# A change to a kernel

A Trainium2 kernel in Tile. Each change is traced through the code before it is run; then its result is given, and at the end why.

## The inputs

From the reference program:

~~~python
kernel_name = 'mk_flamingo_gated_d1_seqx_r4_439fe1'
~~~

The reference program's inputs, by name, type and shape:

~~~text
x: float32 [8, 256, 512]
ctx_2048: float32 [8, 256, 512]
g_xattn: float32 [1]
g_ffn: float32 [1]
L0_xattn_Wq: float32 [1024, 512]
L0_xattn_Wk: float32 [512, 128]
L0_xattn_Wv: float32 [512, 128]
L0_xattn_Wsk: float32 [512, 128]
L0_xattn_Wsv: float32 [512, 128]
L0_xattn_Wo: float32 [512, 512]
L0_ffn_w_router: float32 [512, 128]
L0_ffn_w_gate: float32 [512, 2048]
L0_ffn_w_up: float32 [512, 2048]
L0_ffn_w_down: float32 [256, 512]
L0_ffn_amplitudes: float32 [128, 8, 2]
L0_ffn_expert_scale: float32 [128]
L0_ffn_shared_w_gate: float32 [512, 512]
L0_ffn_shared_w_up: float32 [512, 512]
L0_ffn_shared_w_down: float32 [512, 512]
~~~

## The kernel

This version passes the check below. Lines that stand in the diff are not repeated here, as marked.

~~~python
from contextlib import ExitStack
import concourse.bass as bass
import concourse.tile as tile
from concourse import mybir
from concourse._compat import with_exitstack
from concourse.masks import make_identity
F32 = mybir.dt.float32
I32 = mybir.dt.int32
AF = mybir.ActivationFunctionType
ALU = mybir.AluOpType
AX = mybir.AxisListType
P = 128
B, T, HID = 8, 256, 512
NT = T // P
NC = HID // P
H, HK, D = 32, 8, 16
G = H // HK
NPAIR = HK // 2
Q = 32
NB = T // Q
NW = 3
WIN = 64
COLS = NW * 2 * Q
NK, I = 8, 256
NK2 = NK // 2
E, TOPK = 128, 4
SI = 512
NSI = SI // P
LN_EPS, EPS = 1e-5, 1e-8
MASKED = 1e32
@with_exitstack
def gated_block(
    ctx: ExitStack,
    tc: tile.TileContext,
    x: bass.AP,
    context_t: bass.AP,
    g_xattn: bass.AP,
    g_ffn: bass.AP,
    wq: bass.AP,
    wk: bass.AP,
    wv: bass.AP,
    wsk: bass.AP,
    wsv: bass.AP,
    wo: bass.AP,
    w_router: bass.AP,
    w_gate: bass.AP,
    w_up: bass.AP,
    w_down: bass.AP,
    amplitudes: bass.AP,
    expert_scale: bass.AP,
    sw_gate: bass.AP,
    sw_up: bass.AP,
    sw_down: bass.AP,
    out: bass.AP,
):
    nc = tc.nc
    const = ctx.enter_context(tc.tile_pool(name="const", bufs=1))
    one = ctx.enter_context(tc.tile_pool(name="one", bufs=1))
    two = ctx.enter_context(tc.tile_pool(name="two", bufs=2))
# ... lines 60 to 115 stand in the diff
    nc.vector.tensor_scalar(
        odd_i, rows_i, D, D.bit_length() - 1, op0=ALU.bitwise_and, op1=ALU.logical_shift_right
    )
    kmask = const.tile([P, 2], F32, tag="kmask", name="kmask")
    nc.vector.tensor_copy(kmask[:, 1:2], odd_i)
    nc.vector.tensor_scalar(
        kmask[:, 0:1], kmask[:, 1:2], -1.0, 1.0, op0=ALU.mult, op1=ALU.add
    )
    dist = const.tile([P, NW * Q], F32, tag="dist", name="dist")
    slope = const.tile([P, 1], F32, tag="slope", name="slope")
    for g in range(G):
        d = dist[g * Q : (g + 1) * Q, :]
        nc.gpsimd.iota(
            d, pattern=[[-1, NW * Q]], base=WIN, channel_multiplier=1,
            allow_small_or_imprecise_dtypes=True,
        )
        nc.gpsimd.affine_select(
            out=d, in_=d, compare_op=ALU.is_ge, fill=MASKED, base=WIN,
            pattern=[[-1, NW * Q]], channel_multiplier=1,
        )
        nc.gpsimd.affine_select(
            out=d, in_=d, compare_op=ALU.is_ge, fill=MASKED, base=-1,
            pattern=[[1, NW * Q]], channel_multiplier=-1,
        )
        nc.gpsimd.memset(slope[g * Q : (g + 1) * Q, :], 2.0 ** (-8.0 * g / H))
# ... lines 141 to 209 stand in the diff
                nc.tensor.matmul(
                    pk[:, s, :], lhsT=w_sb[:, c, :], rhs=src[:, c, :],
                    start=(c == 0), stop=(c == NC - 1),
                )
        for par in range(2):
            for s in range(2):
                nc.scalar.activation(
                    kT[:, par, :, s, :], pk[:, s, :].rearrange("p (b k) -> p b k", k=Q),
# ... lines 218 to 224 stand in the diff
                g = 2 * g2 + j
                for c in range(2 * NC):
                    nc.tensor.matmul(
                        pq[:, j, :], lhsT=wq_sb[:, c, g * P : (g + 1) * P],
# ... lines 229 to 272 stand in the diff
            pr = three.tile([P, NPAIR, COLS], F32, tag="pr", name=f"pr_{n}")
            nmax = small.tile([P, NPAIR], F32, tag="nmax", name=f"nm_{n}")
            den = small.tile([P, NPAIR], F32, tag="den", name=f"dn_{n}")
# ... lines 276 to 282 stand in the diff
                )
                nc.scalar.activation(
                    pr[:, p, lo:], pr[:, p, lo:], AF.Exp,
                    bias=nmax[:, p : p + 1], scale=-1.0, accum_out=den[:, p : p + 1],
                )
            probs[u], dens[u] = pr, den
        def divide(u):
            par, qb = u
            lo = first_col(qb)
            rden = small.tile([P, NPAIR], F32, tag="rden", name=f"rd_{b}_{par}_{qb}")
            nc.vector.reciprocal(rden, dens.pop(u))
            for p in range(NPAIR):
                nc.gpsimd.tensor_scalar(
                    probs[u][:, p, lo:], probs[u][:, p, lo:], rden[:, p : p + 1], 1.0,
                    op0=ALU.mult, op1=ALU.mult,
                )
# ... lines 299 to 458 stand in the diff
                gate = ps_gu.tile([P, 2 * I], F32, tag="gu", name=f"gu_{n}_0")
                up = None
                for name in ("wg", "wu"):
                    w_sb = wgu[name, i]
                    if name == "wu":
                        up = ps_gu.tile([P, 2 * I], F32, tag="gu", name=f"gu_{n}_1")
                    for c in range(NC):
                        nc.tensor.matmul(
                            gate if up is None else up, lhsT=hT[:, c, t * P : (t + 1) * P],
                            rhs=w_sb[:, c, :], start=(c == 0), stop=(c == NC - 1),
                        )
                    if name == "wg":
                        if late is not None:
                            late()
                            late = None
                        yield 3.5
                th = two.tile([P, 2 * I], F32, tag="th", name=f"th_{n}")
                nc.scalar.activation(th, gate, AF.Tanh, scale=0.5)
                nc.vector.scalar_tensor_tensor(
                    out=th, in0=th, scalar=1.0, in1=gate, op0=ALU.add, op1=ALU.mult
                )
                def late(t=t, k2=k2, th=th, up=up):
# ... lines 481 to 487 stand in the diff
                            nc.vector.scalar_tensor_tensor(
                                out=mixed[t], in0=part, scalar=cf, in1=mixed[t],
# ... lines 490 to 544 stand in the diff
    "L0_ffn_w_router", "L0_ffn_w_gate", "L0_ffn_w_up", "L0_ffn_w_down",
    "L0_ffn_amplitudes", "L0_ffn_expert_scale",
    "L0_ffn_shared_w_gate", "L0_ffn_shared_w_up", "L0_ffn_shared_w_down",
]
def kernel(**inputs):
    import numpy as np
    import concourse.bacc as bacc
    from concourse.bass_utils import run_bass_kernel_spmd
    nc = bacc.Bacc("TRN2", target_bir_lowering=False, num_devices=1)
    arrays, args = {}, []
    for name in _INS:
# ... lines 556 to 563 stand in the diff
        arrays[f"in_{name}"] = a
        args.append(
            nc.dram_tensor(f"in_{name}", a.shape, mybir.dt.from_np(a.dtype), kind="ExternalInput").ap()
        )
    args.append(nc.dram_tensor("out_0", (B, T, HID), F32, kind="ExternalOutput").ap())
    with tile.TileContext(nc) as tc:
        gated_block(tc, *args)
    r = run_bass_kernel_spmd(nc, [arrays], core_ids=[0])
    return r.results[0]["out_0"]
~~~

## The check

Each version is built for the chip and then run in the instruction-level simulator with its race detector on. The run must end, and the outputs must be finite and agree with the reference within bounds. A version can fail by a data race, a semaphore race, a deadlock, NaN or inf, wrong values, a read of memory that it has not written, or a refusal by the build. The simulator fills memory that was never written with NaN and refuses most reads of bytes that still belong to an earlier tile. Tile gives a tile its slot at its first write; tiles of one tag take their slots in the order in which the code first writes them, while other ready work may be reordered; a deadlock over slots is found when the kernel is built.

## Change 1, to the kernel above

~~~diff
--- before.py
+++ after.py
@@ -60,56 +60,60 @@
     three = ctx.enter_context(tc.tile_pool(name="three", bufs=3))
     small = ctx.enter_context(tc.tile_pool(name="small", bufs=4))
     PS = bass.MemoryType.PSUM
-    ps_gen = ctx.enter_context(tc.tile_pool(name="ps_gen", bufs=5, space=PS))
+    ps_gen = ctx.enter_context(tc.tile_pool(name="ps_gen", bufs=6, space=PS))
     ps_gu = ctx.enter_context(tc.tile_pool(name="ps_gu", bufs=2, space=PS))
-    ps_av = ctx.enter_context(tc.tile_pool(name="ps_av", bufs=1, space=PS))
+    loaded = {}
     def load(b):
         xt = three.tile([P, NT, HID], F32, tag="x", name=f"x_{b}")
-        ctT = two.tile([P, NC, T], F32, tag="aT", name=f"ctT_{b}", bufs=3)
+        ctT = one.tile([P, NC, T], F32, tag="ctT", name=f"ctT_{b}")
         nc.sync.dma_start(xt, x[b].rearrange("(t p) d -> p t d", p=P))
         nc.sync.dma_start(ctT, context_t[b].rearrange("(c p) t -> p c t", p=P))
-        return xt, ctT
-    loaded = {0: load(0)}
+        loaded[b] = xt, ctT
     def weight(src, rows, cols, name, eng):
         t = const.tile([P, rows // P, cols], F32, tag=name, name=name)
         eng.dma_start(t, src.rearrange("(c p) n -> p c n", p=P))
         return t
+    load(0)
     wsk_sb = weight(wsk, HID, HK * D, "wsk", nc.scalar)
     wk_sb = weight(wk, HID, HK * D, "wk", nc.scalar)
+    wq_sb = const.tile([P, 2 * NC, HID], F32, tag="wq", name="wq")
+    for half, eng in enumerate((nc.scalar, nc.sync)):
+        eng.dma_start(
+            wq_sb[:, half * NC : (half + 1) * NC, :],
+            wq[half * HID : (half + 1) * HID].rearrange("(c p) n -> p c n", p=P),
+        )
     wsv_sb = weight(wsv, HID, HK * D, "wsv", nc.scalar)
-    wv_sb = weight(wv, HID, HK * D, "wv", nc.scalar)
-    wq_sb = weight(wq, 2 * HID, HID, "wq", nc.scalar)
-    gates = const.tile([P, 2], F32, tag="gates", name="gates")
-    nc.sync.dma_start(gates[:, 0:1], g_xattn.partition_broadcast(P))
-    nc.sync.dma_start(gates[:, 1:2], g_ffn.partition_broadcast(P))
-    amp = const.tile([E, NK, 2], F32, tag="amp", name="amp")
-    nc.sync.dma_start(amp, amplitudes)
-    escale = const.tile([E, 1], F32, tag="escale", name="escale")
-    nc.sync.dma_start(escale, expert_scale.rearrange("(e o) -> e o", o=1))
-    wo_sb = const.tile([P, 2, 2, HID], F32, tag="wo", name="wo")
-    wo_v = wo.rearrange("(a e par r) n -> e par r a n", a=2, e=2, par=2)
-    for e in range(2):
-        for par in range(2):
-            nc.scalar.dma_start(wo_sb[e * 64 : (e + 1) * 64, par], wo_v[e, par])
-    wr_sb = weight(w_router, HID, E, "wr", nc.sync)
-    sg_sb = weight(sw_gate, HID, SI, "sg", nc.sync)
-    su_sb = weight(sw_up, HID, SI, "su", nc.sync)
-    wgu = {}
-    def load_gu(i):
-        k2 = i % NK2
-        for name, src in (("wg", w_gate), ("wu", w_up)):
-            t = two.tile([P, NC, 2 * I], F32, tag=name, name=f"{name}_{i}")
-            nc.sync.dma_start(
-                t, src.rearrange("(c p) n -> p c n", p=P)[:, :, k2 * 2 * I : (k2 + 1) * 2 * I]
-            )
-            wgu[name, i] = t
-    load_gu(0)
-    wd_sb = weight(w_down, I, HID, "wd", nc.sync)
-    sd_sb = weight(sw_down, SI, HID, "sd", nc.sync)
+    wv_sb = weight(wv, HID, HK * D, "wv", nc.sync)
     ident = const.tile([P, P], F32, tag="ident", name="ident")
     make_identity(nc, ident)
     neghalf = const.tile([P, NT], F32, tag="neghalf", name="neghalf")
     nc.gpsimd.memset(neghalf, -0.5)
+    def norm(xt, tiles, name):
+        n = len(tiles)
+        stats = small.tile([P, NT, 6], F32, tag="stats", name=f"st_{name}")
+        mv = small.tile([P, NT, 2], F32, tag="mv", name=f"mv_{name}")
+        for j, t in enumerate(tiles):
+            nc.vector.bn_stats(stats[:, j, :], xt[:, t, :])
+            nc.vector.bn_aggr(mv[:, j, :], stats[:, j, :])
+        veps = small.tile([P, NT], F32, tag="veps", name=f"ve_{name}")
+        nc.vector.tensor_scalar(veps[:, :n], mv[:, :n, 1], LN_EPS, None, op0=ALU.add)
+        rstd = small.tile([P, NT], F32, tag="rstd", name=f"rs_{name}")
+        nc.gpsimd.tensor_tensor(rstd[:, :n], veps[:, :n], neghalf[:, :n], ALU.pow)
+        xns = []
+        for j, t in enumerate(tiles):
+            xn = two.tile([P, HID], F32, tag="xn", name=f"xn_{name}_{t}")
+            nc.vector.tensor_scalar(
+                xn, xt[:, t, :], mv[:, j, 0:1], rstd[:, j : j + 1],
+                op0=ALU.subtract, op1=ALU.mult,
+            )
+            xns.append(xn)
+        return xns
+    def transposed(dst, src, t, name):
+        pt = ps_gen.tile([P, NC, P], F32, tag="gen", name=f"tr_{name}_{t}")
+        for c in range(NC):
+            nc.tensor.transpose(pt[:, c, :], src[:, c * P : (c + 1) * P], ident)
+        nc.scalar.copy(dst[:, :, t * P : (t + 1) * P], pt)
+    first_normed = norm(loaded[0][0], range(NT), "a0")
     rows_i = const.tile([P, 1], I32, tag="rows_i", name="rows_i")
     nc.gpsimd.iota(rows_i, pattern=[[0, 1]], base=0, channel_multiplier=1)
     odd_i = const.tile([P, 1], I32, tag="odd_i", name="odd_i")
@@ -141,69 +145,71 @@
     nbias = const.tile([P, HK, NW, 2, Q], F32, tag="nbias", name="nbias")
     for kv in range(HK):
         for s in range(2):
-            nc.vector.tensor_scalar(
+            nc.gpsimd.tensor_scalar(
                 nbias[:, kv, :, s, :], dist.rearrange("p (w k) -> p w k", k=Q),
                 slope, 2.0 ** (-8.0 * G * kv / H), op0=ALU.mult, op1=ALU.mult,
             )
-    vbd = const.tile([P, P // Q, NT * 2, NPAIR, G, D], F32, tag="vbd", name="vbd")
-    nc.gpsimd.memset(vbd.rearrange("p a b c g d -> p (a b c g d)"), 0.0)
+    vpad = const.tile([P, NT * 2, (2 * HK + 1) * D], F32, tag="vpad", name="vpad")
+    nc.gpsimd.memset(vpad.rearrange("p a n -> p (a n)"), 0.0)
+    vbd = const.tile([P, P // Q, NT * 2, HK, 2 * D], F32, tag="vbd", name="vbd")
+    gates = const.tile([P, 2], F32, tag="gates", name="gates")
     tg = const.tile([P, 2], F32, tag="tg", name="tg")
-    nc.scalar.activation(tg, gates, AF.Tanh)
-    psq = const.tile([E, NK, 2], F32, tag="psq", name="psq")
-    nc.vector.tensor_mul(psq, amp, amp)
+    wo_sb = const.tile([P, 2, 2, HID], F32, tag="wo", name="wo")
     mix = const.tile([E, NK], F32, tag="mix", name="mix")
-    nc.vector.tensor_add(mix, psq[:, :, 0], psq[:, :, 1])
-    msum = const.tile([E, 1], F32, tag="msum", name="msum")
-    nc.vector.tensor_reduce(msum, mix, AX.X, ALU.add)
-    nc.vector.tensor_scalar(msum, msum, EPS, None, op0=ALU.add)
-    mrec = const.tile([E, 1], F32, tag="mrec", name="mrec")
-    nc.vector.reciprocal(mrec, msum)
-    nc.vector.tensor_scalar(mix, mix, mrec, escale, op0=ALU.mult, op1=ALU.mult)
-    nc.vector.tensor_scalar(mix, mix, 0.5, None, op0=ALU.mult)
-    def norm(xt, name):
-        stats = small.tile([P, NT, 6], F32, tag="stats", name=f"st_{name}")
-        mv = small.tile([P, NT, 2], F32, tag="mv", name=f"mv_{name}")
-        for t in range(NT):
-            nc.vector.bn_stats(stats[:, t, :], xt[:, t, :])
-            nc.vector.bn_aggr(mv[:, t, :], stats[:, t, :])
-        veps = small.tile([P, NT], F32, tag="veps", name=f"ve_{name}")
-        nc.vector.tensor_scalar(veps, mv[:, :, 1], LN_EPS, None, op0=ALU.add)
-        rstd = small.tile([P, NT], F32, tag="rstd", name=f"rs_{name}")
-        nc.gpsimd.tensor_tensor(rstd, veps, neghalf, ALU.pow)
-        xns = []
-        for t in range(NT):
-            xn = two.tile([P, HID], F32, tag="xn", name=f"xn_{name}_{t}")
-            nc.vector.tensor_scalar(
-                xn, xt[:, t, :], mv[:, t, 0:1], rstd[:, t : t + 1],
-                op0=ALU.subtract, op1=ALU.mult,
+    later = {}
+    def other_weights():
+        nc.sync.dma_start(gates[:, 0:1], g_xattn.partition_broadcast(P))
+        nc.sync.dma_start(gates[:, 1:2], g_ffn.partition_broadcast(P))
+        wo_v = wo.rearrange("(c kg r) n -> c r kg n", c=4, kg=4)
+        for c in range(4):
+            nc.sync.dma_start(
+                wo_sb[c * 32 : (c + 1) * 32].rearrange("r kh gp n -> r (kh gp) n"), wo_v[c]
             )
-            xns.append(xn)
-        return xns
-    def transposed(dst, src, t, name):
-        pt = ps_gen.tile([P, NC, P], F32, tag="gen", name=f"tr_{name}_{t}")
-        for c in range(NC):
-            nc.tensor.transpose(pt[:, c, :], src[:, c * P : (c + 1) * P], ident)
-        nc.scalar.copy(dst[:, :, t * P : (t + 1) * P], pt)
-    normed = {}
-    def attention(b):
+        amp = const.tile([E, NK, 2], F32, tag="amp", name="amp")
+        nc.sync.dma_start(amp, amplitudes)
+        escale = const.tile([E, 1], F32, tag="escale", name="escale")
+        nc.sync.dma_start(escale, expert_scale.rearrange("(e o) -> e o", o=1))
+        later["wr"] = weight(w_router, HID, E, "wr", nc.sync)
+        load_gu(0)
+        load_gu(1)
+        later["wd"] = weight(w_down, I, HID, "wd", nc.sync)
+        later["sd"] = weight(sw_down, SI, HID, "sd", nc.sync)
+        return amp, escale
+    def coefficients(amp, escale):
+        nc.scalar.activation(tg, gates, AF.Tanh)
+        psq = const.tile([E, NK, 2], F32, tag="psq", name="psq")
+        nc.gpsimd.tensor_tensor(psq, amp, amp, ALU.mult)
+        nc.gpsimd.tensor_tensor(mix, psq[:, :, 0], psq[:, :, 1], ALU.add)
+        msum = const.tile([E, 1], F32, tag="msum", name="msum")
+        nc.vector.tensor_reduce(msum, mix, AX.X, ALU.add)
+        nc.vector.tensor_scalar(msum, msum, EPS, None, op0=ALU.add)
+        mrec = const.tile([E, 1], F32, tag="mrec", name="mrec")
+        nc.vector.reciprocal(mrec, msum)
+        nc.vector.tensor_scalar(mix, mix, mrec, escale, op0=ALU.mult, op1=ALU.mult)
+        nc.vector.tensor_scalar(mix, mix, 0.5, None, op0=ALU.mult)
+    wgu = {}
+    PIECES = NK2 + 1
+    def load_gu(i):
+        if i >= B * PIECES:
+            return
+        k2 = i % PIECES
+        for name, routed, shared in (("wg", w_gate, sw_gate), ("wu", w_up, sw_up)):
+            t = two.tile([P, NC, 2 * I], F32, tag=name, name=f"{name}_{i}")
+            src = routed[:, k2 * 2 * I : (k2 + 1) * 2 * I] if k2 < NK2 else shared
+            nc.sync.dma_start(t, src.rearrange("(c p) n -> p c n", p=P))
+            wgu[name, i] = t
+    projected = {}
+    def project(b):
+        if b > 0:
+            load(b)
         xt, ctT = loaded[b]
-        xns = normed.pop(b) if b in normed else norm(xt, f"a{b}")
-        xnT = two.tile([P, NC, T], F32, tag="aT", name=f"xnT_{b}", bufs=3)
+        xns = first_normed if b == 0 else norm(xt, range(NT), f"a{b}")
+        yield 1.0
+        xnT = two.tile([P, NC, T], F32, tag="xo", name=f"xnT_{b}")
         for t in range(NT):
             transposed(xnT, xns[t], t, f"x{b}")
-            yield 1.0
-        pv = ps_gen.tile([P, NT, 2, HK * D], F32, tag="gen", name=f"pv_{b}")
-        for t in range(NT):
-            for s, (w_sb, src) in enumerate(((wsv_sb, ctT), (wv_sb, xnT))):
-                for c in range(NC):
-                    nc.tensor.matmul(
-                        pv[:, t, s, :], lhsT=src[:, c, t * P : (t + 1) * P], rhs=w_sb[:, c, :],
-                        start=(c == 0), stop=(c == NC - 1),
-                    )
-        v_sb = one.tile([P, 2, NT * 2, NPAIR * D], F32, tag="v", name=f"v_{b}")
-        nc.scalar.copy(v_sb, pv.rearrange("p t s (e n) -> p e (t s) n", e=2))
-        yield 3.5
-        kT = one.tile([P, 2, NB, 2, Q], F32, tag="kT", name=f"kT_{b}")
+            yield 0.5
+        kT = two.tile([P, 2, NB, 2, Q], F32, tag="kT", name=f"kT_{b}")
         pk = ps_gen.tile([P, 2, T], F32, tag="gen", name=f"pk_{b}")
         for s, (w_sb, src) in enumerate(((wsk_sb, ctT), (wk_sb, xnT))):
             for c in range(NC):
@@ -218,7 +224,7 @@
                     AF.Copy, scale=kmask[:, par : par + 1],
                 )
         yield 3.5
-        qT = one.tile([P, NB, G, Q], F32, tag="qT", name=f"qT_{b}")
+        qT = two.tile([P, NB, G, Q], F32, tag="qT", name=f"qT_{b}")
         for g2 in range(G // 2):
             pq = ps_gen.tile([P, 2, T], F32, tag="gen", name=f"pq_{b}_{g2}")
             for j in range(2):
@@ -229,44 +235,68 @@
                         rhs=(ctT if c < NC else xnT)[:, c % NC, :],
                         start=(c == 0), stop=(c == 2 * NC - 1),
                     )
+                if j == 0:
+                    yield 3.5
             for j in range(2):
                 nc.vector.tensor_scalar(
                     qT[:, :, 2 * g2 + j, :], pq[:, j, :].rearrange("p (b q) -> p b q", q=Q),
                     -0.25, None, op0=ALU.mult,
                 )
-            yield 7.0
-        oT = two.tile([P, 2, 2, T], F32, tag="aT", name=f"oT_{b}", bufs=3)
-        if b + 1 < B:
-            loaded[b + 1] = load(b + 1)
-        pt = one.tile([P, NB, NPAIR, COLS], F32, tag="pt", name=f"pt_{b}")
-        units = [(par, qb) for par in range(2) for qb in range(NB)]
-        probs, dens, avs = {}, {}, {}
-        def spread(par):
-            for qd in range(P // Q):
-                for g in range(G):
-                    nc.sync.dma_start(
-                        vbd[g * Q : (g + 1) * Q, qd, :, :, g].rearrange("p u c d -> p (u c) d"),
-                        v_sb[qd * Q : (qd + 1) * Q, par].rearrange("p u (c d) -> p (u c) d", d=D),
+            yield 3.5
+        pv = ps_gen.tile([P, NT, 2, HK * D], F32, tag="gen", name=f"pv_{b}")
+        for t in range(NT):
+            for s, (w_sb, src) in enumerate(((wsv_sb, ctT), (wv_sb, xnT))):
+                for c in range(NC):
+                    nc.tensor.matmul(
+                        pv[:, t, s, :], lhsT=src[:, c, t * P : (t + 1) * P], rhs=w_sb[:, c, :],
+                        start=(c == 0), stop=(c == NC - 1),
                     )
+        nc.scalar.copy(
+            vpad[:, :, D:].rearrange("p a (k r) -> p a k r", r=2 * D)[:, :, :, :D],
+            pv.rearrange("p t s (k d) -> p (t s) k d", d=D),
+        )
+        projected[b] = kT, qT
+        yield 3.5
+    QT = NB // NT
+    def attention(b):
+        xt, _ = loaded[b]
+        kT, qT = projected.pop(b)
+        pt = one.tile([P, QT, 2, NPAIR, COLS], F32, tag="pt", name=f"pt_{b}")
+        oT = two.tile([P, 2, 2, T], F32, tag="xo", name=f"oT_{b}")
+        units = [
+            (par, qb)
+            for t in range(NT)
+            for par in range(2)
+            for qb in range(t * QT, (t + 1) * QT)
+        ]
+        probs, dens = {}, {}
+        for qd in range(P // Q):
+            for g in range(G):
+                at = D * (1 - g % 2)
+                nc.sync.dma_start(
+                    vbd[g * Q : (g + 1) * Q, qd].rearrange("p a k r -> p a (k r)"),
+                    vpad[qd * Q : (qd + 1) * Q, :, at : at + 2 * HK * D],
+                )
         def first_col(qb):
             return max(0, NW - 1 - qb) * 2 * Q
-        def score(u):
-            par, qb = u
-            first = max(0, qb - NW + 1)
-            lo = first_col(qb)
-            n = f"{b}_{par}_{qb}"
-            scs = []
-            for p in range(NPAIR):
-                rows = slice(32 * p, 32 * (p + 1))
-                sc = ps_gen.tile([P, COLS], F32, tag="gen", name=f"sc_{n}_{p}")
-                nc.tensor.matmul(
-                    sc[:, lo:], lhsT=qT[rows, qb].rearrange("p g q -> p (g q)"),
-                    rhs=kT[rows, par, first : qb + 1].rearrange("p b s k -> p (b s k)"),
-                    start=True, stop=True,
-                )
-                scs.append(sc)
+        def score(us):
+            n = f"{b}_{us[0][0]}_{us[0][1]}"
+            scs = [
+                ps_gen.tile([P, 2, COLS], F32, tag="gen", name=f"sc_{n}_{p}")
+                for p in range(NPAIR)
+            ]
+            for j, (par, qb) in enumerate(us):
+                first = max(0, qb - NW + 1)
+                for p in range(NPAIR):
+                    rows = slice(32 * p, 32 * (p + 1))
+                    nc.tensor.matmul(
+                        scs[p][:, j, first_col(qb) :],
+                        lhsT=qT[rows, qb].rearrange("p g q -> p (g q)"),
+                        rhs=kT[rows, par, first : qb + 1].rearrange("p b s k -> p (b s k)"),
+                        start=True, stop=True,
+                    )
             return scs
-        def soften(u, scs):
+        def soften(u, scs, j):
             par, qb = u
             lo = first_col(qb)
             n = f"{b}_{par}_{qb}"
@@ -276,7 +306,7 @@
             for p in range(NPAIR):
                 kv = 2 * p + par
                 nc.vector.tensor_tensor_reduce(
-                    out=pr[:, p, lo:], in0=scs[p][:, lo:],
+                    out=pr[:, p, lo:], in0=scs[p][:, j, lo:],
                     in1=nbias[:, kv].rearrange("p w s k -> p (w s k)")[:, lo:],
                     scale=1.0, scalar=3.0e38, op0=ALU.add, op1=ALU.min,
                     accum_out=nmax[:, p : p + 1],
@@ -299,160 +329,137 @@
         def turn(u):
             par, qb = u
             lo = first_col(qb)
-            nc.vector.transpose(pt[:, qb, :, lo:], probs.pop(u)[:, :, lo:])
-        def values(u):
-            par, qb = u
-            if qb < NW - 1:
-                return
-            if qb == NW - 1:
-                avs[par] = ps_av.tile([P, 2, T], F32, tag="av", name=f"av_{b}_{par}")
-            av = avs[par]
-            blocks = [qb - NW + 1] if qb < NB - 1 else range(NB - NW, NB)
-            for kb in blocks:
-                nq = min(NW, NB - kb)
+            nc.vector.transpose(pt[:, qb % QT, par, :, lo:], probs.pop(u)[:, :, lo:])
+        def values(t):
+            avs = [
+                ps_gen.tile([P, 2, P], F32, tag="gen", name=f"av_{b}_{t}_{gp}")
+                for gp in range(2)
+            ]
+            q0, q1 = t * QT, (t + 1) * QT
+            kbs = range(max(0, q0 - NW + 1), q1)
+            for kb in kbs:
+                lo, hi = max(kb, q0), min(kb + NW, q1)
                 for s in range(2):
-                    for p in range(NPAIR):
-                        e, a = p % 2, p // 2
-                        rhs = pt[:, kb : kb + nq, p, :].rearrange(
-                            "p b (w s q) -> p b w s q", w=NW, s=2
-                        )
-                        at = rhs[:, 0, NW - 1, s, :]
-                        moving = bass.AP(
-                            tensor=at.tensor, offset=at.offset,
-                            ap=[list(at.ap[0]), [NPAIR * COLS - 2 * Q, nq], [1, Q]],
-                        )
-                        nc.tensor.matmul(
-                            av[64 * e : 64 * (e + 1), a, kb * Q : (kb + nq) * Q],
-                            lhsT=vbd[:, kb % (P // Q), kb // (P // Q) * 2 + s, p].rearrange(
-                                "p g d -> p (g d)"
-                            ),
-                            rhs=moving,
-                            start=(kb == 0 and s == 0 and a == 0),
-                            stop=(kb == NB - 1 and s == 1 and a == 1),
-                            skip_group_check=True,
-                        )
-            if qb == NB - 1:
-                nc.scalar.copy(oT[:, par], av)
-        spread(0)
+                    for kh in range(2):
+                        for c in range(4):
+                            kv = 2 * c + kh
+                            for gp in range(2):
+                                rows = slice(64 * gp, 64 * (gp + 1))
+                                at = pt[
+                                    rows, lo - q0, kh, c,
+                                    ((NW - 1 - lo + kb) * 2 + s) * Q :
+                                    ((NW - 1 - lo + kb) * 2 + s + 1) * Q,
+                                ]
+                                moving = bass.AP(
+                                    tensor=at.tensor, offset=at.offset,
+                                    ap=[
+                                        list(at.ap[0]),
+                                        [2 * NPAIR * COLS - 2 * Q, hi - lo], [1, Q],
+                                    ],
+                                )
+                                nc.tensor.matmul(
+                                    avs[gp][
+                                        32 * c : 32 * (c + 1), kh,
+                                        (lo - q0) * Q : (hi - q0) * Q,
+                                    ],
+                                    lhsT=vbd[
+                                        rows, kb % (P // Q), kb // (P // Q) * 2 + s, kv, :
+                                    ],
+                                    rhs=moving,
+                                    start=(kb == kbs[0] and s == 0 and kh == 0),
+                                    stop=(kb == kbs[-1] and s == 1 and kh == 1),
+                                    skip_group_check=True,
+                                )
+            for gp in range(2):
+                nc.scalar.copy(oT[:, gp, :, t * P : (t + 1) * P], avs[gp])
         n = len(units)
-        for i in range(n + 3):
-            scs = score(units[i]) if i < n else None
-            if 0 <= i - 3 < n:
-                values(units[i - 3])
-            if i - 3 == NB - 1:
-                spread(1)
-            if 0 <= i - 1 < n:
+        scs = None
+        for i in range(n + 2):
+            if i < n and i % 2 == 0:
+                scs = score(units[i : i + 2])
+            if i == n // 2 + 2:
+                values(0)
+                start(tail(b, 0, oT), 0.12)
+            if 1 <= i <= n:
                 divide(units[i - 1])
-            if 0 <= i - 2 < n:
+            if i >= 2:
                 turn(units[i - 2])
-            if scs is not None:
-                soften(units[i], scs)
-            if i == n and b + 1 < B:
-                normed[b + 1] = norm(loaded[b + 1][0], f"a{b + 1}")
-            yield 5.0
-        for t in range(NT):
-            po = ps_gen.tile([P, HID], F32, tag="gen", name=f"po_{b}_{t}")
-            for ch in range(2 * 2):
-                nc.tensor.matmul(
-                    po, lhsT=oT[:, ch // 2, ch % 2, t * P : (t + 1) * P],
-                    rhs=wo_sb[:, ch // 2, ch % 2, :],
-                    start=(ch == 0), stop=(ch == 3),
-                )
-            nc.vector.scalar_tensor_tensor(
-                out=xt[:, t, :], in0=po, scalar=tg[:, 0:1], in1=xt[:, t, :],
-                op0=ALU.mult, op1=ALU.add,
+            if i < n:
+                soften(units[i], scs, i % 2)
+            yield 1.0
+        values(1)
+        start(tail(b, 1, oT), 0.08)
+        yield 0.5
+    hTs, coef = {}, {}
+    def tail(b, t, oT):
+        n = f"{b}_{t}"
+        xt, _ = loaded[b]
+        yield 0.5
+        po = ps_gen.tile([P, HID], F32, tag="gen", name=f"po_{n}")
+        for ch in range(4):
+            nc.tensor.matmul(
+                po, lhsT=oT[:, ch // 2, ch % 2, t * P : (t + 1) * P],
+                rhs=wo_sb[:, ch % 2, ch // 2, :], start=(ch == 0), stop=(ch == 3),
             )
-            yield 3.5
+        nc.vector.scalar_tensor_tensor(
+            out=xt[:, t, :], in0=po, scalar=tg[:, 0:1], in1=xt[:, t, :],
+            op0=ALU.mult, op1=ALU.add,
+        )
+        (xn,) = norm(xt, [t], f"f{b}")
+        yield 2.0
+        if t == 0:
+            hTs[b] = two.tile([P, NC, T], F32, tag="hT", name=f"hT_{b}")
+        hT = hTs[b]
+        transposed(hT, xn, t, f"f{b}")
+        yield 1.0
+        pl = ps_gen.tile([P, E], F32, tag="gen", name=f"pl_{n}")
+        for c in range(NC):
+            nc.tensor.matmul(
+                pl, lhsT=hT[:, c, t * P : (t + 1) * P], rhs=later["wr"][:, c, :],
+                start=(c == 0), stop=(c == NC - 1),
+            )
+        nmax = small.tile([P, 1], F32, tag="rnm", name=f"rnm_{n}")
+        nc.vector.tensor_reduce(nmax, pl, AX.X, ALU.max, negate=True)
+        prob = two.tile([P, E + 4], F32, tag="prob", name=f"prob_{n}")
+        nc.gpsimd.memset(prob[:, E:], -1.0)
+        den = small.tile([P, 1], F32, tag="rdn", name=f"rdn_{n}")
+        nc.scalar.activation(prob[:, :E], pl, AF.Exp, bias=nmax, scale=1.0, accum_out=den)
+        yield 1.0
+        rden = small.tile([P, 1], F32, tag="rrd", name=f"rrd_{n}")
+        nc.vector.reciprocal(rden, den)
+        nc.vector.tensor_scalar(prob[:, :E], prob[:, :E], rden, None, op0=ALU.mult)
+        top = small.tile([P, 8], F32, tag="top", name=f"top_{n}")
+        nc.vector.max(out=top, in_=prob[:, :E])
+        tsum = small.tile([P, 1], F32, tag="tsum", name=f"tsum_{n}")
+        nc.vector.tensor_reduce(tsum, top[:, :TOPK], AX.X, ALU.add)
+        nc.vector.memset(top[:, TOPK:], -1.0)
+        rest = two.tile([P, E + 4], F32, tag="rest", name=f"rest_{n}")
+        nc.vector.match_replace(out=rest, in_to_replace=top, in_values=prob, imm_value=0.0)
+        sel = rest[:, :E]
+        nc.vector.tensor_sub(sel, prob[:, :E], sel)
+        nc.vector.tensor_scalar(tsum, tsum, EPS, None, op0=ALU.add)
+        rts = small.tile([P, 1], F32, tag="rts", name=f"rts_{n}")
+        nc.vector.reciprocal(rts, tsum)
+        yield 2.0
+        pst = ps_gen.tile([P, P], F32, tag="gen", name=f"pst_{n}")
+        nc.tensor.transpose(pst, sel, ident)
+        selT = one.tile([P, P], F32, tag="selT", name=f"selT_{n}")
+        nc.scalar.copy(selT, pst)
+        yield 1.0
+        pc = ps_gen.tile([P, NK], F32, tag="gen", name=f"pc_{n}")
+        nc.tensor.matmul(pc, lhsT=selT, rhs=mix, start=True, stop=True)
+        cf = small.tile([P, NK], F32, tag="cf", name=f"cf_{n}")
+        nc.vector.tensor_scalar(cf, pc, rts, None, op0=ALU.mult)
+        coef[b, t] = cf
+        yield 0.0
     def feed_forward(b):
+        hT = hTs[b]
         xt, _ = loaded.pop(b)
-        xns = norm(xt, f"f{b}")
-        yield 1.0
-        hT = one.tile([P, NC, T], F32, tag="hT", name=f"hT_{b}")
-        for t in range(NT):
-            transposed(hT, xns[t], t, f"f{b}")
-            yield 0.5
-        routed = []
-        for t in range(NT):
-            n = f"{b}_{t}"
-            pl = ps_gen.tile([P, E], F32, tag="gen", name=f"pl_{n}")
-            for c in range(NC):
-                nc.tensor.matmul(
-                    pl, lhsT=hT[:, c, t * P : (t + 1) * P], rhs=wr_sb[:, c, :],
-                    start=(c == 0), stop=(c == NC - 1),
-                )
-            nmax = small.tile([P, 1], F32, tag="rnm", name=f"rnm_{n}")
-            nc.vector.tensor_reduce(nmax, pl, AX.X, ALU.max, negate=True)
-            prob = two.tile([P, E + 4], F32, tag="prob", name=f"prob_{n}")
-            nc.gpsimd.memset(prob[:, E:], -1.0)
-            den = small.tile([P, 1], F32, tag="rdn", name=f"rdn_{n}")
-            nc.scalar.activation(prob[:, :E], pl, AF.Exp, bias=nmax, scale=1.0, accum_out=den)
-            routed.append((prob, den))
-            yield 0.9
-        def pick(t):
-            prob, den = routed[t]
-            n = f"{b}_{t}"
-            rden = small.tile([P, 1], F32, tag="rrd", name=f"rrd_{n}")
-            nc.vector.reciprocal(rden, den)
-            nc.vector.tensor_scalar(prob[:, :E], prob[:, :E], rden, None, op0=ALU.mult)
-            top = small.tile([P, 8], F32, tag="top", name=f"top_{n}")
-            nc.vector.max(out=top, in_=prob[:, :E])
-            tsum = small.tile([P, 1], F32, tag="tsum", name=f"tsum_{n}")
-            nc.vector.tensor_reduce(tsum, top[:, :TOPK], AX.X, ALU.add)
-            nc.vector.memset(top[:, TOPK:], -1.0)
-            rest = two.tile([P, E + 4], F32, tag="rest", name=f"rest_{n}")
-            nc.vector.match_replace(out=rest, in_to_replace=top, in_values=prob, imm_value=0.0)
-            sel = rest[:, :E]
-            nc.vector.tensor_sub(sel, prob[:, :E], sel)
-            nc.vector.tensor_scalar(tsum, tsum, EPS, None, op0=ALU.add)
-            rts = small.tile([P, 1], F32, tag="rts", name=f"rts_{n}")
-            nc.vector.reciprocal(rts, tsum)
-            return sel, rts
-        coef = []
-        def mixture(t, sel, rts):
-            n = f"{b}_{t}"
-            pst = ps_gen.tile([P, P], F32, tag="gen", name=f"pst_{n}")
-            nc.tensor.transpose(pst, sel, ident)
-            selT = one.tile([P, P], F32, tag="selT", name=f"selT_{n}")
-            nc.scalar.copy(selT, pst)
-            yield 0.2
-            pc = ps_gen.tile([P, NK], F32, tag="gen", name=f"pc_{n}")
-            nc.tensor.matmul(pc, lhsT=selT, rhs=mix, start=True, stop=True)
-            cf = small.tile([P, NK], F32, tag="cf", name=f"cf_{n}")
-            nc.vector.tensor_scalar(cf, pc, rts, None, op0=ALU.mult)
-            coef.append(cf)
-        shT = one.tile([P, NSI, T], F32, tag="shT", name=f"shT_{b}")
-        picked = []
         late = None
-        for ic in range(NSI):
-            pg = ps_gu.tile([P, 2, T], F32, tag="gu", name=f"ps_{b}_{ic}")
-            for j, w_sb in enumerate((sg_sb, su_sb)):
-                for c in range(NC):
-                    nc.tensor.matmul(
-                        pg[:, j, :], lhsT=w_sb[:, c, ic * P : (ic + 1) * P], rhs=hT[:, c, :],
-                        start=(c == 0), stop=(c == NC - 1),
-                    )
-            if ic < NT:
-                picked.append(pick(ic))
-            if late is not None:
-                late()
-            def late(ic=ic, pg=pg):
-                th = two.tile([P, 2 * I], F32, tag="th", name=f"sth_{b}_{ic}")
-                nc.scalar.activation(th[:, :T], pg[:, 0, :], AF.Tanh, scale=0.5)
-                nc.vector.scalar_tensor_tensor(
-                    out=th[:, :T], in0=th[:, :T], scalar=1.0, in1=pg[:, 0, :],
-                    op0=ALU.add, op1=ALU.mult,
-                )
-                nc.vector.scalar_tensor_tensor(
-                    out=shT[:, ic, :], in0=th[:, :T], scalar=0.5, in1=pg[:, 1, :],
-                    op0=ALU.mult, op1=ALU.mult,
-                )
-            yield 3.5
-        for t in range(NT):
-            yield from mixture(t, *picked[t])
         mixed = [one.tile([P, I], F32, tag=f"mixed{t}", name=f"mixed_{b}_{t}") for t in range(NT)]
         for k2 in range(NK2):
-            i = b * NK2 + k2
-            if i + 1 < B * NK2:
+            i = b * PIECES + k2
+            if k2 > 0:
                 load_gu(i + 1)
             for t in range(NT):
                 n = f"{b}_{t}_{k2}"
@@ -481,7 +488,7 @@
                     nc.vector.tensor_mul(th, th, up)
                     for j in range(2):
                         k = 2 * k2 + j
-                        part, cf = th[:, j * I : (j + 1) * I], coef[t][:, k : k + 1]
+                        part, cf = th[:, j * I : (j + 1) * I], coef[b, t][:, k : k + 1]
                         if k == 0:
                             nc.vector.tensor_scalar(mixed[t], part, cf, None, op0=ALU.mult)
                         else:
@@ -490,55 +497,90 @@
                                 op0=ALU.mult, op1=ALU.add,
                             )
                 yield 3.5
-        for name in ("wg", "wu"):
-            for k2 in range(NK2):
-                wgu.pop((name, b * NK2 + k2))
+        i = b * PIECES + NK2
+        load_gu(i + 1)
+        shT = one.tile([P, NSI, T], F32, tag="shT", name=f"shT_{b}")
+        mTs = []
+        for ic in range(NSI):
+            pg = ps_gu.tile([P, 2, T], F32, tag="gu", name=f"ps_{b}_{ic}")
+            for j, name in enumerate(("wg", "wu")):
+                for c in range(NC):
+                    nc.tensor.matmul(
+                        pg[:, j, :], lhsT=wgu[name, i][:, c, ic * P : (ic + 1) * P],
+                        rhs=hT[:, c, :], start=(c == 0), stop=(c == NC - 1),
+                    )
+            late()
+            def late(ic=ic, pg=pg):
+                th = two.tile([P, 2 * I], F32, tag="th", name=f"sth_{b}_{ic}")
+                nc.scalar.activation(th[:, :T], pg[:, 0, :], AF.Tanh, scale=0.5)
+                nc.vector.scalar_tensor_tensor(
+                    out=th[:, :T], in0=th[:, :T], scalar=1.0, in1=pg[:, 0, :],
+                    op0=ALU.add, op1=ALU.mult,
+                )
+                nc.vector.scalar_tensor_tensor(
+                    out=shT[:, ic, :], in0=th[:, :T], scalar=0.5, in1=pg[:, 1, :],
+                    op0=ALU.mult, op1=ALU.mult,
+                )
+            yield 3.5
+            if ic >= NSI - NT:
+                t = ic - (NSI - NT)
+                pm = ps_gen.tile([P, 2, P], F32, tag="gen", name=f"pm_{b}_{t}")
+                for j in range(2):
+                    nc.tensor.transpose(pm[:, j, :], mixed[t][:, j * P : (j + 1) * P], ident)
+                mT = one.tile([P, 2, P], F32, tag=f"mT{t}", name=f"mT_{b}_{t}")
+                nc.scalar.copy(mT, pm)
+                mTs.append(mT)
+        late()
+        load_gu(i + 2)
         for t in range(NT):
             n = f"{b}_{t}"
             po = ps_gen.tile([P, HID], F32, tag="gen", name=f"pd_{n}")
+            for j in range(2):
+                nc.tensor.matmul(
+                    po, lhsT=mTs[t][:, j, :], rhs=later["wd"][:, j, :],
+                    start=(j == 0), stop=False,
+                )
             for ic in range(NSI):
                 nc.tensor.matmul(
-                    po, lhsT=shT[:, ic, t * P : (t + 1) * P], rhs=sd_sb[:, ic, :],
-                    start=(ic == 0), stop=False,
-                )
-            if late is not None:
-                late()
-                late = None
-            pm = ps_gen.tile([P, 2, P], F32, tag="gen", name=f"pm_{n}")
-            for i in range(2):
-                nc.tensor.transpose(pm[:, i, :], mixed[t][:, i * P : (i + 1) * P], ident)
-            mT = one.tile([P, 2, P], F32, tag="mT", name=f"mT_{n}")
-            nc.scalar.copy(mT, pm)
-            yield 4.0
-            for i in range(2):
-                nc.tensor.matmul(
-                    po, lhsT=mT[:, i, :], rhs=wd_sb[:, i, :], start=False, stop=(i == 1)
+                    po, lhsT=shT[:, ic, t * P : (t + 1) * P], rhs=later["sd"][:, ic, :],
+                    start=False, stop=(ic == NSI - 1),
                 )
             nc.vector.scalar_tensor_tensor(
                 out=xt[:, t, :], in0=po, scalar=tg[:, 1:2], in1=xt[:, t, :],
                 op0=ALU.mult, op1=ALU.add,
             )
             nc.sync.dma_start(out[b, t * P : (t + 1) * P, :], xt[:, t, :])
-            yield 1.0
-    STEPS_A, STEPS_F = 127.0, 96.0
-    if True:
-        for b in range(B + 1):
-            att = attention(b) if b < B else None
-            ff = feed_forward(b - 1) if b > 0 else None
-            done_a = done_f = 0.0
-            while att is not None or ff is not None:
-                if att is not None and (ff is None or done_a / STEPS_A <= done_f / STEPS_F):
-                    w = next(att, None)
-                    if w is None:
-                        att = None
-                    else:
-                        done_a += w
-                else:
-                    w = next(ff, None)
-                    if w is None:
-                        ff = None
-                    else:
-                        done_f += w
+            yield 5.0
+    active = []
+    now = [0.0]
+    def start(gen, length, at=None, total=None):
+        active.append([now[0] if at is None else at, len(active), gen, length, total or 8.0])
+    def run(until):
+        while active:
+            item = min(active, key=lambda a: a[0])
+            if item[0] >= until:
+                return
+            now[0] = item[0]
+            cost = next(item[2], None)
+            if cost is None:
+                active.remove(item)
+            else:
+                item[0] += cost / item[4] * item[3]
+    start(project(0), 0.05, at=-2.0, total=20.0)
+    run(-1.9)
+    coef_in = other_weights()
+    start(attention(0), 1.0, at=-1.2, total=18.5)
+    start(project(1), 0.6, at=-1.19, total=20.0)
+    run(-0.6)
+    coefficients(*coef_in)
+    for b in range(B):
+        run(float(b))
+        start(feed_forward(b), 1.0, at=float(b), total=80.0)
+        if b + 1 < B:
+            start(attention(b + 1), 0.93, at=b + 0.01, total=18.5)
+        if b + 2 < B:
+            start(project(b + 2), 0.33, at=b + 0.1, total=20.0)
+    run(float(B + 1))
 _INS = [
     "x", "ctx_2048", "g_xattn", "g_ffn",
     "L0_xattn_Wq", "L0_xattn_Wk", "L0_xattn_Wv", "L0_xattn_Wsk", "L0_xattn_Wsv", "L0_xattn_Wo",
@@ -556,8 +598,6 @@
         a = np.asarray(inputs[name])
         if name == "L0_xattn_Wq":
             a = a.reshape(-1, HK, G, D).transpose(0, 2, 1, 3).reshape(a.shape)
-        if name in ("L0_xattn_Wv", "L0_xattn_Wsv"):
-            a = a.reshape(-1, NPAIR, 2, D).transpose(0, 2, 1, 3).reshape(a.shape)
         if name == "ctx_2048":
             a = a.transpose(0, 2, 1)
         a = np.ascontiguousarray(a)
~~~

### Trace

1. Hunks in order.
 - Pools: `ps_gen` 5 to 6 banks, `ps_av` dropped. `ctT` moves to its own tag with one slot. `load(b)` fills `loaded`. Weight DMAs are reordered and partly moved into `other_weights()`.
 - `norm` and `transposed` move up. `norm` takes a tile list.
 - `nbias` is computed on GpSimd. `vpad` (zeroed) feeds a reshaped `vbd`. `gates`, `tg`, `wo_sb`, `mix` are declared, with writes deferred to `other_weights()` and `coefficients()`.
 - `load_gu` runs five pieces per batch, the shared expert being the fifth.
 - `project(b)` is a generator; `kT` and `qT` get two slots.
 - `attention(b)`: units ordered by half, paired score tiles, `pt` reused by both halves, `values(t)` in two `gen` tiles.
 - `tail(b, t, oT)` holds output projection, norm and routing; `feed_forward` keeps the experts.
 - The driver is a virtual-time scheduler, `start`/`run`.
 - Host: the `Wv`/`Wsv` permutation is removed.

2. PSUM. 6 + 2 = 8 banks. The score tile `[P, 2, COLS]` is 2 x 192 x 4 = 1536 bytes, within a 2 KiB bank. `pq` is 2 x 256 x 4 = 2048 bytes. Fits.

3. SBUF, bytes per partition, small tiles rounded to 32.
 - const: four k/v weights 8192, wq 16384, ident 512, dist 384, nbias 6144, vpad 4352, vbd 16384, wo 8192, wr 2048, wd 4096, sd 8192, small ones 480: 75360.
 - three: x 12288, pr 9216: 21504.
 - one: ctT 4096, pt 24576, selT 512, mixed 2048, shT 4096, mT 2048: 37376.
 - two: wg/wu 32768, xo 8192, kT 8192, qT 8192, xn 4096, hT 8192, th 4096, prob/rest 2176: 75904.
 - small: 480 x 4 = 1920.
 - Sum 212064. The Trainium skill's SBUF page gives about 208 KiB usable. The printed tiles fit with about 750 bytes left; the margin is thin.

4. Value layout. Does `vbd` still meet `wo_sb`? Even g takes `at = 16`, giving `[v|0]`; odd g takes `at = 0`, giving `[0|v]`, because `vpad[:, :, D:]` is written at stride 32 and the rest stays zero. So output row within quadrant c is (g%2)*16+d. Head index from `"(c kg r) n"` is 8c + 4kh + 2gp + g%2, which equals 4*(2c+kh) + g. `tail` pairs `oT[:, ch // 2, ch % 2]` (gp, kh) with `wo_sb[:, ch % 2, ch // 2]` (kh, gp). Consistent, and it explains the dropped host permutation.

5. Accumulation in `avs[gp]`. `start` is set for the first kb, s = 0, kh = 0. For each quadrant c that matmul comes before the kh = 1 matmul. The Trainium skill's PSUM page says `first_mm` clears the bits of the bank in the quadrants written, and later matmuls overwrite where bits are clear. Columns kh = 1, and query blocks not yet reached, are thus overwritten first, then added to. The two row halves go to separate tiles, so separate banks. Closes.

6. `gen` slots across yields. `score` holds four banks over two attention steps, and `values(0)` at i = 10 needs two more while `soften(11)` is outstanding: 6. A `pq` held across its new yield would make 7. In project(1) the second `pq` ends at -1.19 + 0.03 x 16 = -0.71, before i = 10. In steady state project(b+2) ends at b + 0.1 + 0.33 x 23/20 = b + 0.48, before i = 10 at b + 0.51. No overlap.

7. `load_gu`. Pieces 0 and 1 are loaded first; k2 = 1, 2, 3 load 2, 3, 4; then `load_gu(i + 1)` loads 5, and `load_gu(i + 2)` loads 6 after the shared pass. Each replaces a piece whose reads stand earlier. At b = 7 indices 40 and 41 return. Closes.

8. New deferred writes: who writes `tg` before its first read? The only writer is `nc.scalar.activation(tg, gates, AF.Tanh)` inside `coefficients`. The driver runs `start(attention(0), 1.0, at=-1.2, total=18.5)`, then `run(-0.6)`, and only then `coefficients(*coef_in)`. The first reader is `tail`: `in0=po, scalar=tg[:, 0:1]`. The question is whether any tail step past its first yield is traced before -0.6.

9. By hand: `units` has 2 x 2 x 4 = 16 entries, so `i == n // 2 + 2` is i = 10. Every earlier attention trip yields 1.0, costing 1.0/18.5 = 0.05405. Trip 10 therefore runs at -1.2 + 0.5405 = -0.6595, below -0.6, so `run` does not return. It calls `values(0)` and `start(tail(b, 0, oT), 0.12)` with `at` = now = -0.6595 and total 8.0.

10. The tail's first `next` ends at `yield 0.5`, adding 0.5/8 x 0.12 = 0.0075: time -0.652. This is still below -0.6, and the next attention trip is at -0.605, so the tail goes on. Its second step emits the `po` matmuls and the `scalar_tensor_tensor` with `tg[:, 0:1]`. It then yields 2.0 (-0.622) and 1.0 (-0.607). The router step is also emitted, reaching -0.592. `run` stops once the remaining items are past -0.6, and `coefficients` follows.

11. Could the scheduler put the Tanh first? In traced order the read precedes the write, so the dependency is write-after-read: the activation must follow the read, if anything orders them. No line fills `tg` earlier; it is only declared with `const.tile`. `gates` is loaded early, but `tg` is a different tile. Thus x for batch 0, half 0 is updated with bytes of `tg` that nobody wrote.

12. `mix` for comparison: its reader is `rhs=mix`, two yields after the router step, at -0.592 + 2.0 x 0.015 = -0.562. That is after `coefficients`, so `mix` closes. `later["wr"]` comes from `other_weights()` before attention starts; it also closes.

13. Weighing: the layout, accumulation, slot and weight-ring checks close, and the space total fits narrowly. The `tg` read is certain, since the trace order is fixed by constants. A tile read before its first write has no slot or contents yet, so the first failure is expected as a read of never-written memory. A builder that instead waits on the missing slot, or refuses, is a lesser possibility, as is an overflow of the thin SBUF margin.

Verdict before the run: it reads memory that it has not written, or goes out of bounds (chance of passing: 4 in 100).

### Result

The version read memory that it had not written, or went out of bounds.

~~~text
RuntimeError: Attempt to read data for sbuf tensor tg_174 (id: 30) accessed memory that's uninitialized
~~~

## Trying a fix

Steps 8 to 11 found this: `tg_174` in the message is the tile `tg`, read by `scalar=tg[:, 0:1]` in `tail(0, 0)` before `coefficients` writes it. The fault sits in `run(-0.6)`, which must stop before the attention trip at -0.6595 that starts that tail.

~~~diff
--- before.py
+++ after.py
@@ -572,5 +572,5 @@
     start(attention(0), 1.0, at=-1.2, total=18.5)
     start(project(1), 0.6, at=-1.19, total=20.0)
-    run(-0.6)
+    run(-0.7)
     coefficients(*coef_in)
     for b in range(B):
~~~

Attention trip 9 runs at -0.7135 and trip 10 at -0.6595, so `run(-0.7)` returns between them and `coefficients` writes `tg` and `mix` before any tail exists. The order of the generator steps stays the same, as do the tiles. The remaining risk is a value fault in the new layout that the early stop hid. Chance of passing: 86 in 100.

The patched version passed the check.

The run confirms that tracing `coefficients` ahead of the first tail removes the failure and that the layout passes as it stands; it was not run on a chip. The patch cures the fault, gives up no part of the change, and the code shows no second place to mend. "must stop before the attention trip at -0.6595" is too strong: calling `coefficients(*coef_in)` before `start(attention(0), ...)` would also put the write first.

## Why change 1 failed

A read traced before the only write is not served by it: Tile builds its dependencies from the access history in trace order, so the Tanh could only be ordered after the read. The kernel before the change traced that activation in straight-line setup code, ahead of any attention. By the code a chip would scale the first half of batch 0's attention output by leftover SBUF bytes (not run).

The trace in hindsight. Steps 8 to 10 decided it, by dating trip 10 and the tail's second step against `run(-0.6)`. Step 12 is false in "two yields after the router step, at -0.592 + 2.0 x 0.015 = -0.562": at -0.562 the tail traces the `pst` transpose, and `rhs=mix` comes after one more `yield 1.0`, at -0.547. Its conclusion that `mix` closes holds.

Step 13's lesser outcomes, a builder that waits or refuses, did not occur: the build completed and the simulator ran. That also settles the SBUF doubt of step 3, whose sum of 212064 bytes a recount gives again. The pass of the patched version bears out the closing of the layout, accumulation and slot checks in steps 4 to 7.

To carry over. When a setup computation is moved behind a scheduler that traces generators by virtual time, compute when the first consumer is traced and compare it with the time bound of the `run` that precedes the setup call.
